# A change to a kernel

A Trainium2 kernel in Tile for eight cores. Each change is traced through the code before it is run; then its result is given, and at the end why.

## The inputs

From the reference program:

~~~python
kernel_name = 'mk_adaln_d1_jaxref_r4_ba4b26'
~~~

The reference program's inputs, by name, type and shape, before any split over the cores:

~~~text
L0_attn_inputs: bfloat16 [8, 1024, 256]
L0_attn_w_in: bfloat16 [768, 256]
L0_attn_w_out: bfloat16 [256, 256]
L0_attn_b_out: bfloat16 [256]
L0_ffn_W_r: bfloat16 [256, 256]
L0_ffn_W_k: bfloat16 [256, 256]
L0_ffn_W_v: bfloat16 [256, 256]
L0_ffn_mu_r: bfloat16 [256]
L0_ffn_mu_k: bfloat16 [256]
L0_c: bfloat16 [8, 256]
L0_wmod: bfloat16 [256, 1536]
~~~

## The kernel

This version passes the check below.

~~~python
import concourse.bass as bass
import concourse.tile as tile
from concourse import mybir
from concourse.libnrt import ArmIdentity, get_dma_mask_from_physical, logical_to_physical_core_id
BF = mybir.dt.bfloat16
F32 = mybir.dt.float32
ALU = mybir.AluOpType
ACT = mybir.ActivationFunctionType
AX = ("core_a", "core_b", "hbm")
NB = 8
H, HD = 16, 16
EPS = 1e-5
def input_shard_spec():
    return {"L0_attn_inputs": (AX, None, None), "L0_c": (AX, None)}
def _target(arm):
    base = arm.logical - arm.logical % 8
    phys = logical_to_physical_core_id(base)
    return phys, ArmIdentity(phys, n=128).pa
def kernel(tc, ins, outs):
    nc = tc.nc
    x_d, w_in_d, w_out_d, b_out_d = (ins[k] for k in ("L0_attn_inputs", "L0_attn_w_in", "L0_attn_w_out", "L0_attn_b_out"))
    wr_d, wk_d, wv_d = ins["L0_ffn_W_r"], ins["L0_ffn_W_k"], ins["L0_ffn_W_v"]
    mur_d, muk_d, c_d, wmod_d = ins["L0_ffn_mu_r"], ins["L0_ffn_mu_k"], ins["L0_c"], ins["L0_wmod"]
    out_d = outs[0]
    RING = 2
    LAG = 4
    import contextlib
    with contextlib.ExitStack() as st:
        cst = st.enter_context(tc.sbuf_pool(name="cst", bufs=1))
        wk = st.enter_context(tc.sbuf_pool(name="wk", bufs=8))
        pp = st.enter_context(tc.sbuf_pool(name="pp", bufs=LAG + 3))
        ps_s = st.enter_context(tc.psum_pool(name="ps_s", bufs=RING))
        ps_a = st.enter_context(tc.psum_pool(name="ps_a", bufs=1))
        ps_m = st.enter_context(tc.psum_pool(name="ps_m", bufs=7 - 2 * RING))
        st.enter_context(tc.manual_schedule())
        xs = cst.tile([128, NB, 256], BF, name="xs")
        xv = x_d[0, :, :].rearrange("(b p) d -> p b d", p=128)
        win = cst.tile([128, 6, 256], BF, name="win")
        wiv = w_in_d[:, :].rearrange("(k p) d -> p k d", p=128)
        wmod = cst.tile([128, 2, 1536], BF, name="wmod")
        wmv = wmod_d[:, :].rearrange("(k p) e -> p k e", p=128)
        ccol = cst.tile([128, 2], BF, name="ccol")
        bcol = cst.tile([128, 2], BF, name="bcol")
        mur = cst.tile([128, 2], BF, name="mur")
        muk = cst.tile([128, 2], BF, name="muk")
        wout = cst.tile([128, 2, 256], BF, name="wout")
        wr = cst.tile([128, 2, 256], BF, name="wr")
        wkk = cst.tile([128, 2, 256], BF, name="wkk")
        wv = cst.tile([128, 2, 256], BF, name="wv")
        nc.sync.dma_start(out=xs[:, 0:2, :], in_=xv[:, 0:2, :])
        nc.scalar.dma_start(out=ccol[:], in_=c_d[0, :].rearrange("(k p) -> p k", p=128))
        nc.sync.dma_start(out=win[:, 0:4, :], in_=wiv[:, 0:4, :])
        nc.sync.dma_start(out=wmod[:, :, 0:512], in_=wmv[:, :, 0:512])
        nc.sync.dma_start(out=win[:, 4:6, :], in_=wiv[:, 4:6, :])
        nc.sync.dma_start(out=xs[:, 2:4, :], in_=xv[:, 2:4, :])
        nc.sync.dma_start(out=wmod[:, :, 512:1536], in_=wmv[:, :, 512:1536])
        for t, d in ((bcol, b_out_d), (mur, mur_d), (muk, muk_d)):
            nc.sync.dma_start(out=t[:], in_=d[:].rearrange("(k p) -> p k", p=128))
        for t, d in ((wout, w_out_d), (wr, wr_d), (wkk, wk_d), (wv, wv_d)):
            nc.sync.dma_start(out=t[:], in_=d[:, :].rearrange("(k p) d -> p k d", p=128))
        nc.sync.dma_start(out=xs[:, 4:8, :], in_=xv[:, 4:8, :])
        onesb = cst.tile([128, 512], BF, name="onesb")
        nc.vector.memset(onesb[:], 1.0)
        ident = cst.tile([128, 128], BF, name="ident")
        nc.gpsimd.affine_select(out=ident[:], in_=onesb[:, 0:128], compare_op=ALU.is_equal, fill=0.0, base=0,
                                pattern=[[-1, 128]], channel_multiplier=1)
        neghalf = cst.tile([128, 4], F32, name="neghalf")
        nc.gpsimd.memset(neghalf[:], -0.5)
        hm4 = cst.tile([128, 4, 2], F32, name="hm4")
        nc.gpsimd.memset(hm4[:], 0.25)
        nc.gpsimd.affine_select(out=hm4[:], in_=hm4[:], compare_op=ALU.is_ge, fill=0.0, base=0,
                                pattern=[[-16, 4], [-64, 2]], channel_multiplier=1)
        nc.gpsimd.affine_select(out=hm4[:], in_=hm4[:], compare_op=ALU.is_ge, fill=0.0, base=15,
                                pattern=[[16, 4], [64, 2]], channel_multiplier=-1)
        hm = cst.tile([128, 4], F32, name="hm")
        nc.vector.tensor_reduce(out=hm[:], in_=hm4[:], op=ALU.max, axis=mybir.AxisListType.X)
        KT = cst.tile([128, 2, 1024], BF, name="KT")
        QM = cst.tile([128, NB, 2, 4, 128], BF, name="QM")
        V = cst.tile([128, NB, H, HD + 1], BF, name="V")
        h2T = cst.tile([128, 2, 1026], BF, name="h2T")
        xb = cst.tile([128, NB, 256], BF, name="xb")
        y = cst.tile([128, NB, 256], BF, name="y")
        rec = cst.tile([128, NB, H], F32, name="rec")
        recv = cst.tile([128, 8, NB, 256], BF, name="recv")
        wu = ps_s.tile([128, 512], F32, name="wu", tag="S")
        for _ in range(6):
            nc.tensor.matmul(wu[:], lhsT=onesb[:, 0:128], rhs=onesb[:], start=True, stop=True)
        sil = cst.tile([128, 2, 2], BF, name="sil")
        def mod_cols(lo, hi):
            pm = ps_m.tile([128, hi - lo], F32, name="pmod", tag="m")
            for m in range(lo, hi):
                for k in range(2):
                    for s in range(2):
                        nc.tensor.matmul(pm[:, m - lo:m - lo + 1], lhsT=wmod[:, k, m * 128:(m + 1) * 128],
                                         rhs=sil[:, k, s:s + 1], start=(k + s == 0), stop=(k + s == 2))
            return pm
        modT = cst.tile([128, 12], F32, name="modT")
        winT = cst.tile([128, 2, 768], BF, name="winT")
        def ln_stats(src, name):
            st6 = wk.tile([128, 6], F32, name=name + "st", tag=name + "st")
            nc.vector.bn_stats(out=st6[:], in_=src)
            mv = wk.tile([128, 2], F32, name=name + "mv", tag=name + "mv")
            nc.vector.bn_aggr(out=mv[:], in_=st6[:])
            ve = wk.tile([128, 1], F32, name=name + "ve", tag=name + "ve")
            nc.vector.tensor_scalar(out=ve[:], in0=mv[:, 1:2], scalar1=EPS, scalar2=None, op0=ALU.add)
            rs = wk.tile([128, 1], F32, name=name + "rs", tag=name + "rs")
            nc.gpsimd.tensor_tensor(out=rs[:], in0=ve[:], in1=neghalf[:, 0:1], op=ALU.pow)
            return mv[:, 0:1], rs[:]
        mv1 = cst.tile([128, NB, 2], F32, name="mv1")
        ve1 = cst.tile([128, NB], F32, name="ve1")
        rs1 = cst.tile([128, NB], F32, name="rs1")
        def ln1_moments(i):
            st6 = wk.tile([128, 6], F32, name="l1st", tag="l1st")
            nc.vector.bn_stats(out=st6[:], in_=xs[:, i, :])
            nc.vector.bn_aggr(out=mv1[:, i, :], in_=st6[:])
        def ln1_rstd(lo, hi):
            nc.vector.tensor_scalar(out=ve1[:, lo:hi], in0=mv1[:, lo:hi, 1], scalar1=EPS, scalar2=None, op0=ALU.add)
            nc.gpsimd.tensor_tensor(out=rs1[:, lo:hi], in0=ve1[:, lo:hi], in1=neghalf[:, 0:hi - lo], op=ALU.pow)
        def ln_apply(src, mv, rs, name):
            xn = wk.tile([128, 256], BF, name=name + "xn", tag=name + "xn")
            nc.vector.tensor_scalar(out=xn[:], in0=src, scalar1=mv, scalar2=rs, op0=ALU.subtract, op1=ALU.mult)
            return xn
        def to_T(xn, dst, sc, bi, name, act=False):
            pt = ps_m.tile([128, 2, 128], BF, name=name, tag="m")
            for k in range(2):
                nc.tensor.transpose(pt[:, k, :], xn[:, k * 128:(k + 1) * 128], ident[:])
            for k in range(2):
                if act and k == 0:
                    nc.scalar.activation(out=dst(k), in_=pt[:, k, :], func=ACT.Identity, scale=sc[:, k:k + 1], bias=bi[:, k:k + 1])
                else:
                    nc.vector.tensor_scalar(out=dst(k), in0=pt[:, k, :], scalar1=sc[:, k:k + 1], scalar2=bi[:, k:k + 1],
                                            op0=ALU.mult, op1=ALU.add)
        def prep(i, early=False):
            xn = ln_apply(xs[:, i, :], mv1[:, i, 0:1], rs1[:, i:i + 1], "l1")
            yield
            hT = wk.tile([128, 2, 128], BF, name="hT", tag="hT")
            to_T(xn, lambda k: hT[:, k, :], modT[:, 2:4], modT[:, 0:2], "phT", act=early)
            yield
            pk = ps_m.tile([128, 2, 2, 128], F32, name="pqk", tag="m")
            for s in range(2):
                for g in range(2):
                    for k in range(2):
                        nc.tensor.matmul(pk[:, s, g, :], lhsT=winT[:, k, s * 256 + g * 128:s * 256 + (g + 1) * 128], rhs=hT[:, k, :],
                                         start=(k == 0), stop=(k == 1))
            qT = wk.tile([128, 2, 128], BF, name="qT", tag="qT")
            nc.vector.tensor_copy(out=qT[:], in_=pk[:, 0, :, :])
            if early:
                nc.scalar.activation(out=KT[:, :, i * 128:(i + 1) * 128], in_=pk[:, 1, :, :], func=ACT.Copy)
            else:
                nc.vector.tensor_copy(out=KT[:, :, i * 128:(i + 1) * 128], in_=pk[:, 1, :, :])
            for e in range(4):
                nc.vector.tensor_scalar(out=QM[:, i, :, e, :], in0=qT[:], scalar1=hm[:, e:e + 1], scalar2=None, op0=ALU.mult)
            yield
            pv = ps_m.tile([128, 256], F32, name="pv", tag="m")
            for k in range(2):
                nc.tensor.matmul(pv[:], lhsT=hT[:, k, :], rhs=winT[:, k, 512:768], start=(k == 0), stop=(k == 1))
            nc.vector.tensor_copy(out=V[:, i, :, 0:HD], in_=pv[:].rearrange("p (h d) -> p h d", h=H))
            yield
        def ln1_late():
            for i in range(4, NB):
                ln1_moments(i)
                if i % 2:
                    yield
            ln1_rstd(4, NB)
            yield
        W = {}
        gates = cst.tile([128, 4], F32, name="gates")
        mus = cst.tile([128, 8], F32, name="mus")
        bbc = cst.tile([128, 256], BF, name="bbc")
        def weights2():
            pm = mod_cols(4, 12)
            nc.vector.tensor_copy(out=modT[:, 4:12], in_=pm[:])
            yield
            nc.vector.tensor_scalar(out=modT[:, 8:10], in0=modT[:, 8:10], scalar1=1.0, scalar2=None, op0=ALU.add)
            sgs, abs_ = [], []
            for o, m, f in ((0, 4, 1.0), (2, 10, 0.5)):
                sg = cst.tile([128, 2], F32, name=f"sg{o}")
                nc.vector.tensor_scalar(out=sg[:], in0=modT[:, m:m + 2], scalar1=0.0, scalar2=2.0 * f, op0=ALU.is_ge, op1=ALU.mult)
                ab = cst.tile([128, 2], F32, name=f"ab{o}")
                nc.vector.tensor_scalar(out=ab[:], in0=modT[:, m:m + 2], scalar1=-1.0, scalar2=0.25, op0=ALU.mult, op1=ALU.max)
                sgs.append(sg), abs_.append(ab)
            for o, m, f in ((0, 4, 1.0), (2, 10, 0.5)):
                nc.vector.tensor_tensor(out=abs_[o // 2][:], in0=modT[:, m:m + 2], in1=abs_[o // 2][:], op=ALU.max)
            for o, m in ((0, mur), (4, muk)):
                nc.vector.tensor_copy(out=mus[:, o:o + 2], in_=m[:])
                nc.vector.tensor_scalar(out=mus[:, o + 2:o + 4], in0=m[:], scalar1=-1.0, scalar2=1.0, op0=ALU.mult, op1=ALU.add)
            for o, m, f in ((0, 4, 1.0), (2, 10, 0.5)):
                nc.vector.scalar_tensor_tensor(out=gates[:, o:o + 2], in0=sgs[o // 2][:], scalar=-f, in1=abs_[o // 2][:], op0=ALU.add, op1=ALU.mult)
            yield
            bg = cst.tile([128, 2], F32, name="bg")
            nc.vector.tensor_tensor(out=bg[:], in0=bcol[:], in1=gates[:, 0:2], op=ALU.mult)
            bls = []
            for k in range(2):
                bl = cst.tile([128, 128], BF, name=f"bl{k}")
                nc.vector.tensor_scalar(out=bl[:], in0=onesb[:, 0:128], scalar1=bg[:, k:k + 1], scalar2=None, op0=ALU.mult)
                bls.append(bl)
            yield
            pb = ps_m.tile([128, 256], F32, name="pb", tag="m")
            for k in range(2):
                nc.tensor.matmul(pb[:, k * 128:(k + 1) * 128], lhsT=bls[k][:], rhs=ident[:], start=True, stop=True)
            nc.vector.tensor_copy(out=bbc[:], in_=pb[:])
            yield
            def tr(src, name):
                pt = ps_m.tile([128, 2, 256], BF, name=name, tag="m")
                for k in range(2):
                    for e in range(2):
                        nc.tensor.transpose(pt[:, k, e * 128:(e + 1) * 128], src[:, e, k * 128:(k + 1) * 128], ident[:])
                return pt
            for src, o, name in ((wout, 0, "woT"), (wv, 2, "wvT")):
                g = cst.tile([128, 2, 256], BF, name=name + "g")
                for e in range(2):
                    nc.vector.tensor_scalar(out=g[:, e, :], in0=src[:, e, :], scalar1=gates[:, o + e:o + e + 1], scalar2=None, op0=ALU.mult)
                yield
                pt = tr(g, name + "p")
                t = cst.tile([128, 2, 256], BF, name=name)
                nc.vector.tensor_copy(out=t[:], in_=pt[:])
                W[name] = t
                yield
            for src, o, name in ((wkk, 4, "wkT"), (wr, 0, "wrT")):
                pt = tr(src, name + "p")
                W[name] = [cst.tile([128, 2, 256], BF, name=f"{name}{s}") for s in range(2)]
                for s in range(2):
                    for k in range(2):
                        nc.vector.tensor_scalar(out=W[name][s][:, k, :], in0=pt[:, k, :], scalar1=mus[:, o + 2 * s + k:o + 2 * s + k + 1], scalar2=None, op0=ALU.mult)
                yield
        A = {}
        def normalise(i, acc):
            nc.vector.reciprocal(out=rec[:, i, :], in_=acc[:, :, HD])
            A[i] = cst.tile([128, H, HD], BF, name=f"A{i}")
            nc.vector.tensor_tensor(out=A[i][:], in0=acc[:, :, 0:HD], in1=rec[:, i, :].unsqueeze(2).to_broadcast([128, H, HD]), op=ALU.mult)
        def post(i, tail=False):
            pt = ps_m.tile([128, 2, 128], BF, name="paT", tag="m")
            Af = A[i][:].rearrange("p h d -> p (h d)")
            for k in range(2):
                nc.tensor.transpose(pt[:, k, :], Af[:, k * 128:(k + 1) * 128], ident[:])
            aT = wk.tile([128, 2, 128], BF, name="aT", tag="aT")
            nc.vector.tensor_copy(out=aT[:], in_=pt[:])
            nc.gpsimd.tensor_tensor(out=xb[:, i, :], in0=xs[:, i, :], in1=bbc[:], op=ALU.add)
            yield
            po = ps_m.tile([128, 256], F32, name="po", tag="m")
            for k in range(2):
                nc.tensor.matmul(po[:], lhsT=aT[:, k, :], rhs=W["woT"][:, k, :], start=(k == 0), stop=(k == 1))
            x1 = wk.tile([128, 256], BF, name="x1", tag="x1")
            nc.vector.tensor_tensor(out=x1[:], in0=po[:], in1=xb[:, i, :], op=ALU.add)
            stats = ln_stats(x1[:], "l2")
            yield 3
            xn = ln_apply(x1[:], *stats, "l2")
            yield
            o = 2 + i * 128
            to_T(xn, lambda k: h2T[:, k, o:o + 128], modT[:, 8:10], modT[:, 6:8], "ph2T", act=tail)
            yield
            pk = ps_m.tile([128, 2, 128], F32, name="pfk", tag="m")
            for d in range(2):
                n = 0
                for s in range(2):
                    for k in range(2):
                        nc.tensor.matmul(pk[:, d, :], lhsT=W["wkT"][s][:, k, d * 128:(d + 1) * 128], rhs=h2T[:, k, o - s:o - s + 128], start=(n == 0), stop=(n == 3))
                        n += 1
            kr = wk.tile([128, 2, 128], BF, name="kr", tag="kr")
            nc.vector.tensor_scalar(out=kr[:], in0=pk[:], scalar1=0.0, scalar2=None, op0=ALU.max)
            k2 = wk.tile([128, 2, 128], BF, name="k2", tag="k2")
            nc.vector.tensor_tensor(out=k2[:], in0=kr[:], in1=kr[:], op=ALU.mult)
            yield
            pr = ps_m.tile([128, 256], F32, name="pfr", tag="m")
            n = 0
            for s in range(2):
                for k in range(2):
                    nc.tensor.matmul(pr[:], lhsT=h2T[:, k, o - s:o - s + 128], rhs=W["wrT"][s][:, k, :], start=(n == 0), stop=(n == 3))
                    n += 1
            t = wk.tile([128, 256], BF, name="t", tag="t")
            nc.scalar.activation(out=t[:], in_=pr[:], func=ACT.Tanh, scale=0.5)
            yield
            pv = ps_m.tile([128, 256], F32, name="pfv", tag="m")
            for d in range(2):
                nc.tensor.matmul(pv[:], lhsT=k2[:, d, :], rhs=W["wvT"][:, d, :], start=(d == 0), stop=(d == 1))
            u = wk.tile([128, 256], BF, name="u", tag="u")
            nc.vector.scalar_tensor_tensor(out=u[:], in0=t[:], scalar=1.0, in1=pv[:], op0=ALU.add, op1=ALU.mult)
            nc.vector.tensor_tensor(out=y[:, i, :], in0=x1[:], in1=u[:], op=ALU.add)
            yield
        ov = out_d[:, :, :].rearrange("r (b p) d -> p r b d", p=128)
        with tc.collective(replica_groups=[list(range(8))], shared_outs=[recv[:]], sems=NB) as cc:
            def send(i):
                for arm in tc.SwitchCoreId([mybir.EngineType.Pool, mybir.EngineType.SP], n=128):
                    phys, pa = _target(arm)
                    r = arm.logical % 8
                    if r:
                        cc.remote_dma(recv[:, r, i, :], y[:, i, :], remote_sem=cc.sems[i], pid=pa.pnc, routing_id=pa.rid,
                                      dma_engine_mask=get_dma_mask_from_physical(int(arm), phys))
                    else:
                        if i == 0:
                            cc.wait_entry_barrier(synchronizes=[recv[:]])
                        tot = 0
                        for q in range(int(arm) // 8 * 8, int(arm) // 8 * 8 + 8):
                            if q != int(arm):
                                tot += bin(get_dma_mask_from_physical(q, int(arm))).count("1")
                        cc.wait_inc(cc.sems[i], tot, acquire=[recv[:, 1:8, i, :]])
                        nc.sync.dma_start(out=ov[:, 0, i, :], in_=y[:, i, :])
                        nc.sync.dma_start(out=ov[:, 1:8, i, :], in_=recv[:, 1:8, i, :])
            units = [(i, j, g) for i in range(NB) for j in [i] + list(range(i)) for g in range(2)]
            N = len(units)
            first_of = {i: min(n for n, x in enumerate(units) if x[0] == i) for i in range(NB)}
            last_of = {i: max(n for n, x in enumerate(units) if x[0] == i) for i in range(NB)}
            acc = {}
            pend = {}
            def scores(n):
                i, j, g = units[n]
                S = ps_s.tile([128, 2, 4, 128], F32, name="S", tag="S")
                for t in range(2):
                    b = 64 * t
                    nc.tensor.matmul(S[:, t], lhsT=KT[b:b + 64, g, j * 128:(j + 1) * 128], rhs=QM[b:b + 64, i, g],
                                     start=True, stop=True, tile_position=(b, 0))
                P = pp.tile([128, 8, 128], BF, name="P", tag="P")
                nc.scalar.activation(out=P[:], in_=S[:].rearrange("p t e q -> p (t e) q"), func=ACT.Exp)
                if j == i:
                    nc.gpsimd.affine_select(out=P[:], in_=P[:], compare_op=ALU.is_ge, fill=0.0, base=0,
                                            pattern=[[0, 8], [1, 128]], channel_multiplier=-1)
                pend[n] = P
            def values(n):
                i, j, g = units[n]
                P = pend.pop(n)
                if n == first_of[i]:
                    acc[i] = ps_a.tile([128, H, HD + 1], F32, name="acc", tag="acc")
                for e in range(8):
                    h = g * 8 + e
                    nc.tensor.matmul(acc[i][:, h, :], lhsT=P[:, e, :], rhs=V[:, j, h, :],
                                     start=(n == first_of[i] and e == 0), stop=(n == last_of[i] and e == 7), skip_group_check=True)
                if n == last_of[i]:
                    normalise(i, acc.pop(i))
            ln1_moments(0)
            th = cst.tile([128, 2], F32, name="th")
            nc.scalar.activation(out=th[:], in_=ccol[:], func=ACT.Tanh, scale=0.5)
            ch = cst.tile([128, 2], F32, name="ch")
            nc.vector.tensor_scalar(out=ch[:], in0=ccol[:], scalar1=0.5, scalar2=None, op0=ALU.mult)
            silf = cst.tile([128, 2], F32, name="silf")
            nc.vector.scalar_tensor_tensor(out=silf[:], in0=th[:], scalar=1.0, in1=ch[:], op0=ALU.add, op1=ALU.mult)
            nc.vector.tensor_copy(out=sil[:, :, 0], in_=silf[:])
            nc.vector.tensor_tensor(out=sil[:, :, 1], in0=silf[:], in1=sil[:, :, 0], op=ALU.subtract)
            ln1_moments(1)
            ln1_rstd(0, 2)
            nc.gpsimd.memset(V[:, :, :, HD:HD + 1], 1.0)
            nc.gpsimd.memset(h2T[:, :, 0:2], 0.0)
            pT = ps_s.tile([128, 4, 256], BF, name="pwT", tag="S")
            for e in range(4):
                for k in range(2):
                    nc.tensor.transpose(pT[:, e, k * 128:(k + 1) * 128], win[:, e, k * 128:(k + 1) * 128], ident[:])
            nc.scalar.activation(out=winT[:, :, 0:256].rearrange("p k (e f) -> p e k f", e=2),
                                 in_=pT[:, 0:2, :].rearrange("p e (k f) -> p e k f", k=2), func=ACT.Copy)
            xns = prep(0, True), prep(1, True)
            for x in xns:
                next(x)
            nc.vector.tensor_copy(out=winT[:, :, 256:512].rearrange("p k (e f) -> p e k f", e=2),
                                  in_=pT[:, 2:4, :].rearrange("p e (k f) -> p e k f", k=2))
            pm = mod_cols(0, 4)
            nc.vector.tensor_copy(out=modT[:, 0:2], in_=pm[:, 0:2])
            nc.vector.tensor_scalar(out=modT[:, 2:4], in0=pm[:, 2:4], scalar1=1.0, scalar2=None, op0=ALU.add)
            next(xns[0])
            next(xns[1])
            next(xns[0])
            pT2 = ps_s.tile([128, 2, 256], BF, name="pwT2", tag="S")
            for e in range(2):
                for k in range(2):
                    nc.tensor.transpose(pT2[:, e, k * 128:(k + 1) * 128], win[:, 4 + e, k * 128:(k + 1) * 128], ident[:])
            nc.scalar.activation(out=winT[:, :, 512:768].rearrange("p k (e f) -> p e k f", e=2),
                                 in_=pT2[:].rearrange("p e (k f) -> p e k f", k=2), func=ACT.Copy)
            scores(0)
            scores(1)
            next(xns[1])
            ln1_moments(2)
            ln1_moments(3)
            ln1_rstd(2, 4)
            for x in xns:
                for _ in x:
                    pass
            class Side:
                def __init__(self, name, gen, at):
                    self.name, self.gen, self.at = name, gen, at
            side = []
            done = set()
            sends = []
            def advance(x, now, gap):
                try:
                    w = next(x.gen)
                    x.at = now + max(gap, w or 0) if gap > 1 else now + 1
                except StopIteration:
                    side.remove(x)
                    done.add(x.name)
                    if x.name[0] == "o":
                        sends.append((now + 3, int(x.name[1:])))
            def step(now, rate, gap=2):
                ran = 0
                for x in list(side):
                    if ran < rate and x.at <= now and (x.name[0] != "o" or "w" in done):
                        advance(x, now, gap)
                        ran += 1
            def flush_sends(now):
                for x in list(sends):
                    if x[0] <= now:
                        send(x[1])
                        sends.remove(x)
            done |= {"p0", "p1"}
            for name, gen, at in (("p2", prep(2), 2), ("p3", prep(3), 3), ("l", ln1_late(), 6), ("w", weights2(), 5),
                                  ("p4", prep(4), 12), ("p5", prep(5), 18), ("p6", prep(6), 28), ("p7", prep(7), 42)):
                side.append(Side(name, gen, at))
            n = 2
            while n < N + LAG:
                if n < N:
                    i = units[n][0]
                    while i and f"p{i}" not in done:
                        advance([x for x in side if x.name == f"p{i}"][0], n, 1)
                    scores(n)
                if n >= LAG:
                    m = n - LAG
                    values(m)
                    if m == last_of[units[m][0]]:
                        side.append(Side(f"o{units[m][0]}", post(units[m][0], units[m][0] == NB - 1), n + 1))
                step(n, 2, 1 if n < 8 or n > 58 else 2)
                flush_sends(n)
                n += 1
            while side or sends:
                step(n, 3, 1)
                flush_sends(n)
                n += 1
~~~

## The check

Each version is built for the chip and then run in the instruction-level simulator with its race detector on. The run must end, and the outputs must be finite and agree with the reference within bounds. A version can fail by a data race, a semaphore race, a deadlock, NaN or inf, wrong values, a read of memory that it has not written, or a refusal by the build. The simulator fills memory that was never written with NaN and refuses most reads of bytes that still belong to an earlier tile. Tile gives a tile its slot at its first write; tiles of one tag take their slots in the order in which the code first writes them, while other ready work may be reordered; a deadlock over slots is found when the kernel is built.

## Change 1, to the kernel above

~~~diff
--- before.py
+++ after.py
@@ -23,6 +23,8 @@
     mur_d, muk_d, c_d, wmod_d = ins["L0_ffn_mu_r"], ins["L0_ffn_mu_k"], ins["L0_c"], ins["L0_wmod"]
     out_d = outs[0]
     RING = 2
+    DVE_RATE, PE_RATE = 0.9, 0.32
+    ACCS = 1
     LAG = 4
     import contextlib
     with contextlib.ExitStack() as st:
@@ -30,8 +32,8 @@
         wk = st.enter_context(tc.sbuf_pool(name="wk", bufs=8))
         pp = st.enter_context(tc.sbuf_pool(name="pp", bufs=LAG + 3))
         ps_s = st.enter_context(tc.psum_pool(name="ps_s", bufs=RING))
-        ps_a = st.enter_context(tc.psum_pool(name="ps_a", bufs=1))
-        ps_m = st.enter_context(tc.psum_pool(name="ps_m", bufs=7 - 2 * RING))
+        ps_a = st.enter_context(tc.psum_pool(name="ps_a", bufs=ACCS))
+        ps_m = st.enter_context(tc.psum_pool(name="ps_m", bufs=8 - ACCS - 2 * RING))
         st.enter_context(tc.manual_schedule())
         xs = cst.tile([128, NB, 256], BF, name="xs")
         xv = x_d[0, :, :].rearrange("(b p) d -> p b d", p=128)
@@ -74,6 +76,7 @@
                                 pattern=[[16, 4], [64, 2]], channel_multiplier=-1)
         hm = cst.tile([128, 4], F32, name="hm")
         nc.vector.tensor_reduce(out=hm[:], in_=hm4[:], op=ALU.max, axis=mybir.AxisListType.X)
+        hm3 = cst.tile([128, 2, 128], BF, name="hm3")
         KT = cst.tile([128, 2, 1024], BF, name="KT")
         QM = cst.tile([128, NB, 2, 4, 128], BF, name="QM")
         V = cst.tile([128, NB, H, HD + 1], BF, name="V")
@@ -132,10 +135,10 @@
                                             op0=ALU.mult, op1=ALU.add)
         def prep(i, early=False):
             xn = ln_apply(xs[:, i, :], mv1[:, i, 0:1], rs1[:, i:i + 1], "l1")
-            yield
+            yield 1, 0.5, 0.13
             hT = wk.tile([128, 2, 128], BF, name="hT", tag="hT")
             to_T(xn, lambda k: hT[:, k, :], modT[:, 2:4], modT[:, 0:2], "phT", act=early)
-            yield
+            yield 1, 0.66, 0.53
             pk = ps_m.tile([128, 2, 2, 128], F32, name="pqk", tag="m")
             for s in range(2):
                 for g in range(2):
@@ -148,21 +151,20 @@
                 nc.scalar.activation(out=KT[:, :, i * 128:(i + 1) * 128], in_=pk[:, 1, :, :], func=ACT.Copy)
             else:
                 nc.vector.tensor_copy(out=KT[:, :, i * 128:(i + 1) * 128], in_=pk[:, 1, :, :])
-            for e in range(4):
+                nc.gpsimd.tensor_tensor(out=QM[:, i, :, 3, :], in0=qT[:], in1=hm3[:], op=ALU.mult)
+                yield 1, 0.6, 0
+            for e in range(4 if early else 3):
                 nc.vector.tensor_scalar(out=QM[:, i, :, e, :], in0=qT[:], scalar1=hm[:, e:e + 1], scalar2=None, op0=ALU.mult)
-            yield
+            yield 1, 0.33, 0.26
             pv = ps_m.tile([128, 256], F32, name="pv", tag="m")
             for k in range(2):
                 nc.tensor.matmul(pv[:], lhsT=hT[:, k, :], rhs=winT[:, k, 512:768], start=(k == 0), stop=(k == 1))
             nc.vector.tensor_copy(out=V[:, i, :, 0:HD], in_=pv[:].rearrange("p (h d) -> p h d", h=H))
-            yield
         def ln1_late():
             for i in range(4, NB):
                 ln1_moments(i)
-                if i % 2:
-                    yield
+                yield 1, 0.45, 0
             ln1_rstd(4, NB)
-            yield
         W = {}
         gates = cst.tile([128, 4], F32, name="gates")
         mus = cst.tile([128, 8], F32, name="mus")
@@ -170,7 +172,7 @@
         def weights2():
             pm = mod_cols(4, 12)
             nc.vector.tensor_copy(out=modT[:, 4:12], in_=pm[:])
-            yield
+            yield 2, 0.85, 0
             nc.vector.tensor_scalar(out=modT[:, 8:10], in0=modT[:, 8:10], scalar1=1.0, scalar2=None, op0=ALU.add)
             sgs, abs_ = [], []
             for o, m, f in ((0, 4, 1.0), (2, 10, 0.5)):
@@ -186,7 +188,7 @@
                 nc.vector.tensor_scalar(out=mus[:, o + 2:o + 4], in0=m[:], scalar1=-1.0, scalar2=1.0, op0=ALU.mult, op1=ALU.add)
             for o, m, f in ((0, 4, 1.0), (2, 10, 0.5)):
                 nc.vector.scalar_tensor_tensor(out=gates[:, o:o + 2], in0=sgs[o // 2][:], scalar=-f, in1=abs_[o // 2][:], op0=ALU.add, op1=ALU.mult)
-            yield
+            yield 1, 0.45, 0
             bg = cst.tile([128, 2], F32, name="bg")
             nc.vector.tensor_tensor(out=bg[:], in0=bcol[:], in1=gates[:, 0:2], op=ALU.mult)
             bls = []
@@ -194,12 +196,12 @@
                 bl = cst.tile([128, 128], BF, name=f"bl{k}")
                 nc.vector.tensor_scalar(out=bl[:], in0=onesb[:, 0:128], scalar1=bg[:, k:k + 1], scalar2=None, op0=ALU.mult)
                 bls.append(bl)
-            yield
+            yield 2, 0.33, 0.13
             pb = ps_m.tile([128, 256], F32, name="pb", tag="m")
             for k in range(2):
                 nc.tensor.matmul(pb[:, k * 128:(k + 1) * 128], lhsT=bls[k][:], rhs=ident[:], start=True, stop=True)
             nc.vector.tensor_copy(out=bbc[:], in_=pb[:])
-            yield
+            yield 1, 0.4, 0
             def tr(src, name):
                 pt = ps_m.tile([128, 2, 256], BF, name=name, tag="m")
                 for k in range(2):
@@ -210,19 +212,19 @@
                 g = cst.tile([128, 2, 256], BF, name=name + "g")
                 for e in range(2):
                     nc.vector.tensor_scalar(out=g[:, e, :], in0=src[:, e, :], scalar1=gates[:, o + e:o + e + 1], scalar2=None, op0=ALU.mult)
-                yield
+                yield 1, 0.33, 0.26
                 pt = tr(g, name + "p")
                 t = cst.tile([128, 2, 256], BF, name=name)
                 nc.vector.tensor_copy(out=t[:], in_=pt[:])
                 W[name] = t
-                yield
+                yield 1, 0.4, 0
             for src, o, name in ((wkk, 4, "wkT"), (wr, 0, "wrT")):
                 pt = tr(src, name + "p")
                 W[name] = [cst.tile([128, 2, 256], BF, name=f"{name}{s}") for s in range(2)]
                 for s in range(2):
                     for k in range(2):
                         nc.vector.tensor_scalar(out=W[name][s][:, k, :], in0=pt[:, k, :], scalar1=mus[:, o + 2 * s + k:o + 2 * s + k + 1], scalar2=None, op0=ALU.mult)
-                yield
+                yield 1, 1.03, 0.26
         A = {}
         def normalise(i, acc):
             nc.vector.reciprocal(out=rec[:, i, :], in_=acc[:, :, HD])
@@ -236,19 +238,21 @@
             aT = wk.tile([128, 2, 128], BF, name="aT", tag="aT")
             nc.vector.tensor_copy(out=aT[:], in_=pt[:])
             nc.gpsimd.tensor_tensor(out=xb[:, i, :], in0=xs[:, i, :], in1=bbc[:], op=ALU.add)
-            yield
+            yield 1, 0.34, 0.26
             po = ps_m.tile([128, 256], F32, name="po", tag="m")
             for k in range(2):
                 nc.tensor.matmul(po[:], lhsT=aT[:, k, :], rhs=W["woT"][:, k, :], start=(k == 0), stop=(k == 1))
             x1 = wk.tile([128, 256], BF, name="x1", tag="x1")
             nc.vector.tensor_tensor(out=x1[:], in0=po[:], in1=xb[:, i, :], op=ALU.add)
+            if not tail:
+                yield 1, 0.5, 0
             stats = ln_stats(x1[:], "l2")
-            yield 3
+            yield 2, 0.26, 0
             xn = ln_apply(x1[:], *stats, "l2")
-            yield
+            yield 1, 0.5, 0.13
             o = 2 + i * 128
             to_T(xn, lambda k: h2T[:, k, o:o + 128], modT[:, 8:10], modT[:, 6:8], "ph2T", act=tail)
-            yield
+            yield 1, 0.33, 0.53
             pk = ps_m.tile([128, 2, 128], F32, name="pfk", tag="m")
             for d in range(2):
                 n = 0
@@ -259,8 +263,8 @@
             kr = wk.tile([128, 2, 128], BF, name="kr", tag="kr")
             nc.vector.tensor_scalar(out=kr[:], in0=pk[:], scalar1=0.0, scalar2=None, op0=ALU.max)
             k2 = wk.tile([128, 2, 128], BF, name="k2", tag="k2")
-            nc.vector.tensor_tensor(out=k2[:], in0=kr[:], in1=kr[:], op=ALU.mult)
-            yield
+            (nc.vector if tail else nc.gpsimd).tensor_tensor(out=k2[:], in0=kr[:], in1=kr[:], op=ALU.mult)
+            yield 1, 0, 0.53
             pr = ps_m.tile([128, 256], F32, name="pfr", tag="m")
             n = 0
             for s in range(2):
@@ -269,14 +273,13 @@
                     n += 1
             t = wk.tile([128, 256], BF, name="t", tag="t")
             nc.scalar.activation(out=t[:], in_=pr[:], func=ACT.Tanh, scale=0.5)
-            yield
+            yield 1, 0.34, 0.26
             pv = ps_m.tile([128, 256], F32, name="pfv", tag="m")
             for d in range(2):
                 nc.tensor.matmul(pv[:], lhsT=k2[:, d, :], rhs=W["wvT"][:, d, :], start=(d == 0), stop=(d == 1))
             u = wk.tile([128, 256], BF, name="u", tag="u")
             nc.vector.scalar_tensor_tensor(out=u[:], in0=t[:], scalar=1.0, in1=pv[:], op0=ALU.add, op1=ALU.mult)
-            nc.vector.tensor_tensor(out=y[:, i, :], in0=x1[:], in1=u[:], op=ALU.add)
-            yield
+            (nc.vector if tail else nc.gpsimd).tensor_tensor(out=y[:, i, :], in0=x1[:], in1=u[:], op=ALU.add)
         ov = out_d[:, :, :].rearrange("r (b p) d -> p r b d", p=128)
         with tc.collective(replica_groups=[list(range(8))], shared_outs=[recv[:]], sems=NB) as cc:
             def send(i):
@@ -327,6 +330,7 @@
                 if n == last_of[i]:
                     normalise(i, acc.pop(i))
             ln1_moments(0)
+            ln1_rstd(0, 1)
             th = cst.tile([128, 2], F32, name="th")
             nc.scalar.activation(out=th[:], in_=ccol[:], func=ACT.Tanh, scale=0.5)
             ch = cst.tile([128, 2], F32, name="ch")
@@ -336,9 +340,10 @@
             nc.vector.tensor_copy(out=sil[:, :, 0], in_=silf[:])
             nc.vector.tensor_tensor(out=sil[:, :, 1], in0=silf[:], in1=sil[:, :, 0], op=ALU.subtract)
             ln1_moments(1)
-            ln1_rstd(0, 2)
+            ln1_rstd(1, 2)
             nc.gpsimd.memset(V[:, :, :, HD:HD + 1], 1.0)
             nc.gpsimd.memset(h2T[:, :, 0:2], 0.0)
+            nc.vector.tensor_copy(out=hm3[:].rearrange("p k q -> p (k q)"), in_=hm[:, 3:4].to_broadcast([128, 256]))
             pT = ps_s.tile([128, 4, 256], BF, name="pwT", tag="S")
             for e in range(4):
                 for k in range(2):
@@ -346,8 +351,7 @@
             nc.scalar.activation(out=winT[:, :, 0:256].rearrange("p k (e f) -> p e k f", e=2),
                                  in_=pT[:, 0:2, :].rearrange("p e (k f) -> p e k f", k=2), func=ACT.Copy)
             xns = prep(0, True), prep(1, True)
-            for x in xns:
-                next(x)
+            next(xns[0])
             nc.vector.tensor_copy(out=winT[:, :, 256:512].rearrange("p k (e f) -> p e k f", e=2),
                                   in_=pT[:, 2:4, :].rearrange("p e (k f) -> p e k f", k=2))
             pm = mod_cols(0, 4)
@@ -356,15 +360,16 @@
             next(xns[0])
             next(xns[1])
             next(xns[0])
-            pT2 = ps_s.tile([128, 2, 256], BF, name="pwT2", tag="S")
+            next(xns[1])
+            scores(0)
+            next(xns[1])
+            scores(1)
+            pT2 = ps_m.tile([128, 2, 256], BF, name="pwT2", tag="m")
             for e in range(2):
                 for k in range(2):
                     nc.tensor.transpose(pT2[:, e, k * 128:(k + 1) * 128], win[:, 4 + e, k * 128:(k + 1) * 128], ident[:])
-            nc.scalar.activation(out=winT[:, :, 512:768].rearrange("p k (e f) -> p e k f", e=2),
-                                 in_=pT2[:].rearrange("p e (k f) -> p e k f", k=2), func=ACT.Copy)
-            scores(0)
-            scores(1)
-            next(xns[1])
+            nc.vector.tensor_copy(out=winT[:, :, 512:768].rearrange("p k (e f) -> p e k f", e=2),
+                                  in_=pT2[:].rearrange("p e (k f) -> p e k f", k=2))
             ln1_moments(2)
             ln1_moments(3)
             ln1_rstd(2, 4)
@@ -372,51 +377,55 @@
                 for _ in x:
                     pass
             class Side:
-                def __init__(self, name, gen, at):
-                    self.name, self.gen, self.at = name, gen, at
+                def __init__(self, name, gen, at, dve=0.3, pe=0.0):
+                    self.name, self.gen, self.at, self.dve, self.pe = name, gen, at, dve, pe
             side = []
-            done = set()
+            done = {"p0", "p1"}
             sends = []
-            def advance(x, now, gap):
+            credit = [0.0, 0.0]
+            def advance(x, now):
+                credit[0] -= x.dve
+                credit[1] -= x.pe
                 try:
-                    w = next(x.gen)
-                    x.at = now + max(gap, w or 0) if gap > 1 else now + 1
+                    w, x.dve, x.pe = next(x.gen)
+                    x.at = now + w
                 except StopIteration:
                     side.remove(x)
                     done.add(x.name)
                     if x.name[0] == "o":
                         sends.append((now + 3, int(x.name[1:])))
-            def step(now, rate, gap=2):
-                ran = 0
+            def step(now):
                 for x in list(side):
-                    if ran < rate and x.at <= now and (x.name[0] != "o" or "w" in done):
-                        advance(x, now, gap)
-                        ran += 1
+                    if x.at <= now and (x.name[0] != "o" or "w" in done) and (x.name[0] != "p" or int(x.name[1:]) < 4 or "l" in done) and credit[0] > 0 and (x.pe == 0 or credit[1] > 0):
+                        advance(x, now)
             def flush_sends(now):
                 for x in list(sends):
                     if x[0] <= now:
                         send(x[1])
                         sends.remove(x)
-            done |= {"p0", "p1"}
-            for name, gen, at in (("p2", prep(2), 2), ("p3", prep(3), 3), ("l", ln1_late(), 6), ("w", weights2(), 5),
+            for name, gen, at in (("p2", prep(2), 2), ("p3", prep(3), 3), ("l", ln1_late(), 5), ("w", weights2(), 6),
                                   ("p4", prep(4), 12), ("p5", prep(5), 18), ("p6", prep(6), 28), ("p7", prep(7), 42)):
                 side.append(Side(name, gen, at))
             n = 2
             while n < N + LAG:
+                credit[0] = min(credit[0] + DVE_RATE, 1.2)
+                credit[1] = min(credit[1] + PE_RATE, 0.6)
                 if n < N:
                     i = units[n][0]
                     while i and f"p{i}" not in done:
-                        advance([x for x in side if x.name == f"p{i}"][0], n, 1)
+                        advance([x for x in side if x.name == f"p{i}"][0], n)
                     scores(n)
                 if n >= LAG:
                     m = n - LAG
                     values(m)
                     if m == last_of[units[m][0]]:
-                        side.append(Side(f"o{units[m][0]}", post(units[m][0], units[m][0] == NB - 1), n + 1))
-                step(n, 2, 1 if n < 8 or n > 58 else 2)
+                        credit[0] -= 0.5
+                        side.append(Side(f"o{units[m][0]}", post(units[m][0], units[m][0] == NB - 1), n + 1, 0.2, 0.13))
+                step(n)
                 flush_sends(n)
                 n += 1
             while side or sends:
-                step(n, 3, 1)
+                credit[:] = 9.0, 9.0
+                step(n)
                 flush_sends(n)
                 n += 1
~~~

### Trace

1. Diff, in order.
   - New constants `DVE_RATE`, `PE_RATE`, `ACCS = 1`; the PSUM pools become `bufs=ACCS` and `8 - ACCS - 2 * RING`.
   - New SBUF tile `hm3` [128,2,128] bf16.
   - `prep`: yields carry triples; in the late form the e=3 slice of `QM` moves to gpsimd with one more yield; the final yield goes.
   - `ln1_late`: one yield per block, none after `ln1_rstd`. `weights2`: triples only.
   - `post`: one more yield unless tail, and the final yield goes; `k2` and `y` move to gpsimd unless tail.
   - Prologue: rstd split into (0,1) and (1,2); `hm3` written; `pwT2` moves from tag "S" to "m" and its copy from ACT to DVE; the `next` and `scores` calls are reordered.
   - Scheduler: credits replace `rate`/`gap`; p4 to p7 are gated on "l" in `step` only.

2. PSUM banks. S is [128,2,4,128] fp32, 4 KiB or two banks, times RING 2 gives 4. `acc` is 16*17*4 = 1088 bytes, one bank. `ps_m` gets 8-1-4 = 3, as 7-4 gave before. The new occupant `pwT2` is 2*256*2 = 1024 bytes, so it fits one slot of tag "m". The sum is 8 banks.

3. Tag "S" order: `wu` in slot 0, `pwT` in slot 1, then S0 and S1. Could S1 wait on a reader issued later? The readers of `pwT` are the ACT copy into columns 0:256 and the DVE copy into 256:512, both written before `scores(0)`. Tag "m": every tile is allocated, filled and evacuated inside one generator segment, `pwT2` included (transposes, then `nc.vector.tensor_copy(out=winT[:, :, 512:768]...`). No holder crosses a yield, so three slots cannot be tied up by suspended generators.

4. `wk` tags have 8 slots. Eight preps take 8 of `l1xn`, `hT`, `qT`; eight posts take 8 of `x1`, `k2`, `t`, `u`; `l1st` is taken 8 times. No tag is reused at all, so longer lifetimes such as `qT` across the added yield cost nothing. Tag P is untouched, 7 slots for a lag of 4.

5. Prologue by hand. xns[0] first does `ln_apply`; `rs1[:,0:1]` comes from `ln1_rstd(0, 1)` after `ln1_moments(0)`. `modT[:,0:4]` is written next. Then [0] makes hT, [1] does `ln_apply` (rs1 column 1 from `ln1_rstd(1, 2)`), and [0] makes pk, giving KT block 0 and QM[0]. That uses winT columns 0:512, both halves written. [1] makes hT, and `scores(0)` reads unit (0,0,0). [1] makes pk, and `scores(1)` reads unit (0,0,1), also block 0. Does any V product read winT 512:768 before its write? The pv segment follows the third yield in the early form, and each generator has had exactly three `next` calls; the draining `for _ in x` stands after the pwT2 copy. Early form: `range(4)`, and the extra yield is inside the `else`, so the count of three holds.

6. `hm3`: is it written before the first late prep? `nc.vector.tensor_copy(out=hm3[:].rearrange(...), in_=hm[:, 3:4].to_broadcast([128, 256]))` stands before the pwT transposes; `hm` was reduced earlier. Values are 0.25 or 0, exact in bf16, so `QM[:, i, :, 3, :]` equals the old product with scalar `hm[:, 3:4]`. Shapes: out [128,2,128], in0 [128,2,128], in1 [128,2,128]. All is SBUF, so the Trainium skill's ban on GpSimd touching PSUM is not met. `k2` (kr, kr) and `y` (x1, u) are also SBUF bf16; `pv` in PSUM stays with nc.vector.

7. Triples: `w, x.dve, x.pe = next(x.gen)` needs every yield reached through `advance` to carry three values. prep, ln1_late, weights2 and post have no bare yield left. StopIteration passes to the except clause.

8. Forced advance: `while i and f"p{i}" not in done` ignores the "l" gate. Would p4 be forced at n=20 before `ln1_late` has written rs1 4:8? Credits (DVE, PE) by hand:
   - n=2: (.9,.32), p2 first, DVE .6.
   - n=3: 1.2, p2 and p3 run, .4.
   - n=4: p2 pk, p3 hT, (.04,-.06).
   - n=5: .94, less .5 for o0, gives .44; p2's QM segment leaves -.16; p3 and l are blocked.
   - n=6: .74; p2 is forced and finishes, .41; p3 pk leaves -.25.
   - n=7: p3 QM, then l's first, -.25.
   - n=8: p3 ends, l's second, -.13.
   - n=9: .77-.5 = .27, l's third, -.18.
   - n=10: l's fourth, .27, and w's first, -.03.
   - n=11: l's fifth call runs `ln1_rstd(4, NB)` and ends.
   "l" is done nine units before n=20. p3 is done at n=8, before its need at n=12.

9. Posts read `h2T` at o-1, the last column of block i-1. Can post i reach its fk segment before post i-1 has run `to_T`? Both sit in `side` in order; at an equal stage the earlier has `at` no later and is tested first, and credit only falls within a step, so no overtaking occurs among posts 0 to 6. Post 7 drops one yield. o6 is appended at n=59, o7 at n=75. Even with o6 untouched until the drain: o6 A 76, B 77, stats 78, apply 80, to_T 81; o7 A 76, B 77, apply 79, to_T 80, fk 81, and o6 precedes it in the list at 81. In fact o6 has 16 units first. Block 0 reads column 1, from the memset of 0:2.

10. Termination. Posts need "w"; w is ahead of p4 to p7 in the list and has no gate. The tail loop sets credit to 9 each trip and n rises, so every `at` is reached. `W[...]` and `bbc` are complete when "w" is in done. Sends follow post completion plus 3, so `i == 0` comes first and the entry barrier precedes the other waits.

11. `y` is now a Pool result read by `cc.remote_dma` or `nc.sync.dma_start`. On Pool, issue order is not completion; the Trainium skill says completion of a Pool instruction gates whatever waits on its semaphore. The read names `y[:, i, :]`, the same tile and slice that gpsimd wrote, so it is a tracked dependency needing no manual semaphore. How the collective helper issues its DMA is not printed. Pool-to-Pool pairs (affine_select on P, the QM write, k2, y) share no cross-partition reads.

12. Engine neighbours: the gpsimd write of QM e=3 and the vector writes of e=0..2 are disjoint; the matmul reads `QM[b:b+64, i, g]` after both by tile tracking. A later yield cannot let scores(i) in, since "p{i}" enters `done` only at the generator's end. Growth is 512 bytes of SBUF.

13. Weighing: no fault followed. The riskiest new access is the DMA read of Pool-written `y`, closed by the shared slice `y[:, i, :]`; next is the forced p4, closed by "l" ending at n=11. The forecast is a pass.

Verdict before the run: it passes the check (chance of passing: 88 in 100).

### Result

The version passed the check.

## Why change 1 passed

A near version read memory that it had not written, or went out of bounds:

~~~text
concourse.bass_interp.WorkerFailure: Worker process crashed during simulation: 1 (exit code 1), 2 (exit code 1), 3 (exit code 1), 4 (exit code 1), 5 (exit code 1), 6 (exit code 1), 7 (exit code 1), 8 (exit code 1)
Worker 1 raised RuntimeError: Attempt to read data for sbuf tensor rs1_173 (id: 36) accessed memory that's uninitialized
(The other workers' errors are in this exception's `raised`, and on stderr.)
~~~

From that version to this one:

~~~diff
--- before.py
+++ after.py
@@ -397,5 +397,5 @@
             def step(now):
                 for x in list(side):
-                    if x.at <= now and (x.name[0] != "o" or "w" in done) and credit[0] > 0 and (x.pe == 0 or credit[1] > 0):
+                    if x.at <= now and (x.name[0] != "o" or "w" in done) and (x.name[0] != "p" or int(x.name[1:]) < 4 or "l" in done) and credit[0] > 0 and (x.pe == 0 or credit[1] > 0):
                         advance(x, now)
             def flush_sends(now):
@@ -404,5 +404,5 @@
                         send(x[1])
                         sends.remove(x)
-            for name, gen, at in (("p2", prep(2), 2), ("p3", prep(3), 3), ("w", weights2(), 6), ("l", ln1_late(), 6),
+            for name, gen, at in (("p2", prep(2), 2), ("p3", prep(3), 3), ("l", ln1_late(), 5), ("w", weights2(), 6),
                                   ("p4", prep(4), 12), ("p5", prep(5), 18), ("p6", prep(6), 28), ("p7", prep(7), 42)):
                 side.append(Side(name, gen, at))
~~~

The easiest place to break is `prep(4)`, whose first segment reads `rs1[:, i:i + 1]`; only `ln1_rstd(4, NB)`, in the last segment of `ln1_late`, writes columns 4 to 7.

The near version listed "w" before "l" (both at 6) and had no "l" gate. By hand its DVE credit runs as follows. At n=7 "w" takes 0.3. "l" makes its first to third calls at n=8, 10 and 11, leaving 0.02. At n=12 the credit is 0.92; "w" takes 0.33 and the fourth "l" call 0.45, so 0.14 is left. "p4", due at 12, passes `credit[0] > 0` and reads `rs1` before any write of that column. The message names `rs1` but not the reader; by this count "p4" is the only reader of a column of `rs1` that is not yet written.

In this version "l" stands before "w", at 5. Its calls fall at n=7 to 11, and the fifth runs `ln1_rstd(4, NB)`, one trip before "p4" is due. The clause `"l" in done` also holds "p4" to "p7" in `step` whatever the credit. The forced `advance` ignores that clause, but first needs "p4" at n=20.

The rule comes from code and message: a read must be issued after the write that fills its bytes, since tile tracking cannot order a read behind a later write.

On a chip. No chip run of this version is shown, and a pass in the simulator leaves that open.

The trace in hindsight. The forecast was right. Step 8 decided it; its credits recount exactly, with "l" ending at n=11, "p4" due at 12 and first needed at n=20. The step asked only about the forced path, while the near version fell on the ordinary `step` path, which its count and the noted gate also close. Step 11 rested partly on the collective helper, whose code is not printed; the pass settles in the simulator the reads of `y[:, i, :]` after a Pool write, and step 9's post order. Whether the new list order alone, or the gate alone, would pass was not run; by the hand count each would put this read of `rs1` after its write (with the gate alone "l" ends at n=13, and "p4" follows it).

To carry over. When a change replaces fixed pacing of interleaved generators by credits, count by hand when each producer's last segment runs against the earliest trip at which its consumer may run, on both the ordinary and the forced path.
